# A change to a kernel

A Trainium2 kernel in raw Bass for eight cores. Each change is traced through the code before it is run; then its result is given, and at the end why.

## The inputs

From the reference program:

~~~python
kernel_name = 'mk_adaln_d1_jaxref_1024_30c6e8'
~~~

The reference program's inputs, by name, type and shape, before any split over the cores:

~~~text
L0_attn_hidden_states: float32 [4, 4096, 1024]
L0_attn_position_embeddings: float32 [25, 1024]
L0_attn_Wq: float32 [1024, 1024]
L0_attn_Wk: float32 [1024, 1024]
L0_attn_Wv: float32 [1024, 1024]
L0_attn_Wpost: float32 [1024, 1024]
L0_attn_Wrel: float32 [1024, 1024]
L0_attn_per_dim_scale: float32 [128]
L0_ffn_W_r: float32 [1024, 1024]
L0_ffn_W_k: float32 [1024, 1024]
L0_ffn_W_v: float32 [1024, 1024]
L0_ffn_mu_r: float32 [1024]
L0_ffn_mu_k: float32 [1024]
L0_c: float32 [4, 1024]
L0_wmod: float32 [1024, 6144]
~~~

## The kernel

This version passes the check below. Parts that the changes do not touch are left out, as marked.

~~~python
import numpy as np
import ml_dtypes
import concourse.bass as bass
import concourse.mybir as mybir
from concourse.bass_utils import run_bass_kernel_spmd
from contextlib import ExitStack
F32 = mybir.dt.float32
BF16 = mybir.dt.bfloat16
AF = mybir.ActivationFunctionType
ALU = mybir.AluOpType
bfdt = ml_dtypes.bfloat16
B, S, HID, H, P = 4, 4096, 1024, 8, 25
CH = 12
T = 2064
SH1 = 2040
GROUPS = [[9, 9, 8, 9], [9, 9, 8, 9], [9, 8, 8, 9], [9, 8, 8, 9], [9, 8, 8, 9]]
NTILE = 17
CW = 432
KW = 120
MIR = 112 * 200 + 1024
QS_CONST = float((128.0 ** -0.5) / np.log(2.0))
K_SCALE = float(np.log(1.0 + np.e) / np.log(2.0))
ROWS = [min(128, T - 128 * t) for t in range(NTILE)]
BLK = []
for _gs in GROUPS:
    BLK.append((sum(n for _, n in BLK), CH * sum(_gs)))
GRP = []
# ... lines 28 to 32 left out
LN_HI = [-(-(bt + bn) // 128) for bt, bn in BLK]
FB = [(0, 1, 2), (3, 4, 5), (6, 7, 8), (9, 10, 11), (12, 13, 14), (15, 16)]
STAGE = [("ca", "mod"), ("sa", "mod"), ("wq", "cast"), ("wk", "cast"), ("wv", "cast"), ("wrel", "cast"),
         ("ga", "mod"), ("wpost", "gate"), ("wr", "cast"), ("cb", "mod"), ("sb", "mod"), ("gb", "mod"),
         ("wk2", "cast"), ("wv2", "gate")]
MODCOL = {"sa": 0, "ca": 1, "ga": 2, "sb": 3, "cb": 4, "gb": 5}
LOAD_NO = {n: 8 * i for i, (n, _) in enumerate(STAGE)}
USE_NO = {n: 8 * sum(1 for m, k in STAGE[:i] if k == kind) for i, (n, kind) in enumerate(STAGE)}
SC_AT = [{4: 0, 8: 1, 12: 2, 16: 3}] + [{0: 0, 5: 1, 10: 2, 15: 3}] * 4
DA_AT = [{7: 0, 11: 1, 15: 2, 19: 3}] + [{3: 0, 8: 1, 13: 2, 18: 3}] * 4
BD_AT = [{5: 0, 9: 1, 13: 2, 17: 3}] + [{9: 0, 10: 1, 11: 2, 12: 3}] * 3 + [{}]
LN_AT = [{2: 7, 9: 8, 13: 9}, {2: 10, 7: 11, 12: 12}, {2: 13, 7: 14, 12: 15, 17: 16}, {2: 17, 7: 18, 12: 19}, {}]
POST_AT = [{21: (0,), 22: (1,), 23: (2,)}, {8: (3,), 18: (4,), 23: (5,)}, {8: (6,), 13: (7,), 23: (8,)},
           {8: (9,), 13: (10,), 18: (11,)}, {8: (12,), 13: (13,), 18: (14,), 23: (15, 16)}]
STG_AT = [{2 * i + 2: [("wpost", i)] for i in range(8)},
          {3 * i + j: [(("wr", "cb")[j], i)] for i in range(8) for j in range(2)},
          {**{i: [("sb", i)] for i in range(8)}, **{11 + i: [("gb", i)] for i in range(8)}},
          {**{10 + i: [("wk2", i)] for i in range(8)}, **{18 + i: [("wv2", i)] for i in range(6)}},
          {0: [("wv2", 6)], 1: [("wv2", 7)]}]
ORDER = [(n, c) for n in ("ca", "sa", "wq", "wk", "wv", "wrel", "ga", "wpost") for c in range(8)]
ORDER += [x for b in range(1, 5) for s in sorted(STG_AT[b]) for x in STG_AT[b][s]]
POS = {x: n for n, x in enumerate(ORDER)}
KIND = dict(STAGE)
def unit_of(b, s):
    if b == 0:
        i = {0: 0, 6: 1, 8: 2, 10: 3, 12: 4, 14: 5, 16: 6, 18: 7}.get(s)
        return None if i is None else ("v", 1, i)
    if b < 4:
        return ("qkv"[s // 8], b + 1, s % 8)
    return ("k2", 0, s // 3) if s % 3 == 1 else None
def build_program():
    nc = bass.Bass("TRN2", target_bir_lowering=False)
    x_in = nc.dram_tensor("x_in", [T, HID], F32, kind="ExternalInput").ap()
    w_in = {w: nc.dram_tensor(w, [HID, HID], F32, kind="ExternalInput").ap()
            for w in ("wq", "wk", "wv", "wpost", "wrel", "wr", "wk2", "wv2")}
    wmod_in = nc.dram_tensor("wmod", [HID, 6 * HID], F32, kind="ExternalInput").ap()
    pos_in = nc.dram_tensor("posf", [128, 8 * P], F32, kind="ExternalInput").ap()
    c_in = nc.dram_tensor("cfm", [128, 8], F32, kind="ExternalInput").ap()
    pds_in = nc.dram_tensor("pds", [128, 1], F32, kind="ExternalInput").ap()
    mur_in = nc.dram_tensor("mur", [128, 8], F32, kind="ExternalInput").ap()
    muk_in = nc.dram_tensor("muk", [128, 8], F32, kind="ExternalInput").ap()
    id_in = nc.dram_tensor("ident", [128, 128], BF16, kind="ExternalInput").ap()
    mask_in = nc.dram_tensor("mask", [128, 108], BF16, kind="ExternalInput").ap()
    tm_in = nc.dram_tensor("tmask", [128, 64], BF16, kind="ExternalInput").ap()
    x2d = nc.dram_tensor("x2d", [T, HID], F32, kind="Internal").ap()
    mir = [nc.dram_tensor(f"mir{i}", [1, MIR], BF16, kind="Internal").ap() for i in range(4)]
    out_hbm = nc.dram_tensor("out", [T, HID], F32, kind="ExternalOutput").ap()
    stk = ExitStack()
    e = stk.enter_context
    def sb(name, cols, dt, rows=128):
        return e(nc.sbuf_tensor(name, [rows, cols], dt))
    def sem(name):
        return e(nc.semaphore(name))
    wt = [sb(f"wt{i}", 8192, BF16) for i in range(5)]
    hb = [sb(f"h{i}", 8 * CW, BF16) for i in range(3)]
# ... lines 88 to 91 left out
    st = [sb(f"st{i}", 1024, F32) for i in range(4)]
    xt = [sb(f"xt{i}", 1024, F32) for i in range(3)]
    xc = [sb(f"xc{i}", 1024, F32) for i in range(2)]
    acc, gt = sb("acc", 1024, F32), sb("gate", 1024, F32)
# ... lines 96 to 106 left out
    cTM = sb("c_tm", 64, BF16)
# ... lines 108 to 110 left out
    cS, cTH = sb("c_s", 8, F32), sb("c_th", 8, F32)
    cQ = sb("c_q", 4, F32)
    cRK = sb("c_relk", 200, BF16)
    col = {n: sb("col_" + n, 8, F32) for n in ("ca", "sa", "cb", "sb")}
    PT = e(nc.psum_tensor("PT", [128, 1024], BF16))
    PD = [e(nc.psum_tensor(f"PD{i}", [128, 512], F32)) for i in range(3)]
    PA = [e(nc.psum_tensor(f"PA{i}", [128, 1024], F32)) for i in range(2)]
    FBANK = [p[:, 0:512] for p in PD] + [p[:, 512 * i:512 * i + 512] for p in PA for i in range(2)]
    s_ld = {n: sem("ld_" + n) for n in ("c", "pds", "id", "pos", "mask", "tm", "mur", "muk")}
    s_st = [sem(f"st_full{i}") for i in range(4)]
    s_xt = [sem(f"xt_full{i}") for i in range(3)]
    s_xc = [sem(f"xc_full{i}") for i in range(2)]
    s_xf = [sem(f"x2_full{i}") for i in range(3)]
    s_sx = [sem(f"x2_stored{i}") for i in range(2)]
    s_so = [sem(f"out_stored{i}") for i in range(4)]
    s_mz = sem("mir_zeroed")
    s_ma = [sem(f"mir_full{i}") for i in range(4)]
    s_sh = [sem(f"shx_full{i}") for i in range(3)]
    p_tr, p_col, p_gate = sem("pe_tr"), sem("pe_col"), sem("pe_gate")
    p_q, p_k, p_v, p_rel, p_bd = sem("pe_q"), sem("pe_k"), sem("pe_v"), sem("pe_rel"), sem("pe_bd")
    p_sc, p_dn, p_av, p_po = sem("pe_sc"), sem("pe_dn"), sem("pe_av"), sem("pe_po")
    p_k2, p_r, p_v2 = sem("pe_k2"), sem("pe_r"), sem("pe_v2")
    d_cst, d_seq, d_ve, d_xn, d_he = sem("dv_const"), sem("dv_seq"), sem("dv_vareps"), sem("dv_xn"), sem("dv_hevict")
    d_mod, d_col, d_g0, d_wg, d_k = sem("dv_mod"), sem("dv_col"), sem("dv_gcopy"), sem("dv_wgate"), sem("dv_k")
    d_rel, d_mask, d_nrm, d_po = sem("dv_rel"), sem("dv_mask"), sem("dv_norm"), sem("dv_post")
    d_d, d_xk, d_xr = sem("dv_diff"), sem("dv_xk"), sem("dv_xr")
    d_rv, d_out = sem("dv_rv"), sem("dv_out")
    a_cst, a_cast, a_q, a_v, a_bd = sem("act_const"), sem("act_cast"), sem("act_q"), sem("act_v"), sem("act_bd")
    a_tanh, a_exp, a_ln, a_rc = sem("act_tanh"), sem("act_exp"), sem("act_ln"), sem("act_rcp")
    a_re, a_ka, a_th = sem("act_relu"), sem("act_ka"), sem("act_tanh_r")
    g_pow, g_z = sem("pool_pow"), sem("pool_zero")
    USED = {"cast": a_cast, "mod": d_mod, "gate": d_wg}
    def h3(buf, a, n):
        return buf[:].rearrange("p (c w) -> p c w", c=8)[:, :, a:a + n]
    def xbuf(n):
        if n < NTILE:
            return xt[n % 3], s_xt[n % 3], n // 3
        t = n - NTILE
        if t // 3 % 2 == 0:
            return xt[t % 3], s_xt[t % 3], len([m for m in range(NTILE) if m % 3 == t % 3]) + t // 6
        return (gt, acc, xc[1])[t % 3], s_xf[t % 3], t // 6
    def ln_rows(n):
        return ROWS[n % NTILE]
    def ln_dests(n):
        if n >= NTILE:
            return [(0, 1 + 128 * ((n - NTILE) % 3), 0, ln_rows(n))]
        out = []
        for b in range(5):
            lo, hi = max(128 * n, BLK[b][0] - 12), min(128 * n + ROWS[n], sum(BLK[b]))
            if lo < hi:
                out.append((b, 12 + lo - BLK[b][0], lo - 128 * n, hi - lo))
        return out
    def pt_of(n):
        if n < 4:
            return [PT[:], PA[0][:, 0:512].bitcast(BF16), PA[0][:, 512:1024].bitcast(BF16),
                    PA[1][:, 0:512].bitcast(BF16)][n]
        return PT[:]
    def last_of(t):
        return [i for i, (b, gi, g0, nq) in enumerate(GRP) if BLK[b][0] + g0 < 128 * t + ROWS[t]][-1]
    def f_units():
        for f in range(len(FB)):
            for ot in range(8):
                yield ("k2", f, ot)
            for i in range(len(FB[f])):
                for hf in range(2):
                    yield ("r", f, 2 * i + hf)
            for i in range(len(FB[f])):
                for hf in range(2):
                    yield ("v2", f, 2 * i + hf)
    NCOL = [sum(ROWS[t] for t in ts) for ts in FB]
    BANK = {}
    def tensor(t):
        freed = {}
        count = [0]
        def pd(key, done, value):
            i = count[0] % 3
            count[0] += 1
            if i in freed:
                t.wait_ge(*freed[i])
            freed[i] = (done, value)
            BANK[key] = PD[i]
            return PD[i]
        def transposes(n):
            r = ln_rows(n)
            t.wait_ge(d_xn, n + 1)
            if n >= 4:
                t.wait_ge(d_he, n if n > 4 else 1)
            if n == 0:
                t.wait_ge(s_ld["id"], 16)
            for ct in range(8):
                m = t.transpose(out=pt_of(n)[:, 128 * ct:128 * ct + r], in_=xn[n % 2][0:r, 128 * ct:128 * ct + 128],
                                identity=cID[0:r, 0:r])
            m.then_inc(p_tr, 1)
        def column(i, name):
            t.wait_ge(d_mod, USE_NO[name] + 8)
            if i == 0:
                t.wait_ge(d_cst, 2)
            ps = pd(("col", i), d_col, i + 1)
            for j in range(8):
                m = t.matmul(out=ps[:, j:j + 1], lhsT=acc[:, 128 * j:128 * j + 128], rhs=c1F[:, 0:1],
                             start=True, stop=True)
            m.then_inc(p_col, 1)
        def gate(i, name):
            t.wait_ge(d_mod, USE_NO[name] + 8)
            for hf in range(2):
                ps = pd(("gate", i, hf), d_g0, 2 * i + hf + 1)
                t.matmul(out=ps[:, 0:512], lhsT=c1F[:], rhs=acc[:, 512 * hf:512 * hf + 512],
                         start=True, stop=True).then_inc(p_gate, 1)
        def qk_unit(kind, b, ot):
            bn = BLK[b][1]
            if ot == 0:
                t.wait_ge(d_he, LN_HI[b])
                t.wait_ge(a_cast, USE_NO["w" + kind] + 8)
            if kind == "q":
                ps, w, lo, n, done = pd(("q", b, ot), a_q, 8 * b + ot + 1), wt[0], 12, bn, p_q
            else:
                ps, w, lo, n, done = pd(("k", b, ot), d_k, 8 * b + ot + 1), wt[1], 0, bn + 12, p_k
            for ct in range(8):
                m = t.matmul(out=ps[:, 0:n], lhsT=w[:, 1024 * ct + 128 * ot:1024 * ct + 128 * ot + 128],
                             rhs=hb[b % 3][:, CW * ct + lo:CW * ct + lo + n], start=(ct == 0), stop=(ct == 7))
            m.then_inc(done, 1)
        def v_unit(b, i):
            g0, m, hf = GRP[4 * b + i // 2][2], GRP[4 * b + i // 2][3] + 12, i % 2
            if i == 0:
                t.wait_ge(a_cast, USE_NO["wv"] + 8)
            ps = pd(("v", b, i), a_v, 8 * b + i + 1)
            for ct in range(8):
                mm = t.matmul(out=ps[0:m, 0:512], lhsT=hb[b % 3][:, CW * ct + g0:CW * ct + g0 + m],
                             rhs=wt[2][:, 1024 * ct + 512 * hf:1024 * ct + 512 * hf + 512],
                             start=(ct == 0), stop=(ct == 7))
            mm.then_inc(p_v, 1)
        def relk():
            t.wait_ge(a_cast, USE_NO["wrel"] + 8)
            t.wait_ge(d_cst, 4)
            ps = pd("relk", d_rel, 1)
            for h in range(H):
                for ct in range(8):
                    m = t.matmul(out=ps[:, P * h:P * h + P],
                                 lhsT=wt[4][:, 1024 * ct + 128 * h:1024 * ct + 128 * h + 128],
                                 rhs=cPB[:, P * ct:P * ct + P], start=(ct == 0), stop=(ct == 7))
            m.then_inc(p_rel, 1)
        def bd(gn):
            b, gi, g0, nq = GRP[gn]
            if gi == 0:
                t.wait_ge(a_q, 8 * b + 8)
            if gn == 0:
                t.wait_ge(d_rel, 1)
            ps = pd(("bd", gn), a_bd, gn + 1)
            for h in range(H):
                m = t.matmul(out=ps[0:112, P * h:P * h + P], lhsT=qb[b % 2][:, CW * h + g0:CW * h + g0 + 112],
                             rhs=cRK[:, P * h:P * h + P], start=True, stop=True)
            m.then_inc(p_bd, 1)
        def scores(gn):
            b, gi, g0, nq = GRP[gn]
            kn = nq + 12
            sc, q, k, x = PA[3 * gn % 2], qb[b % 2], kb[b % 2], shx[gn % 3]
            t.wait_ge(d_k, 8 * b + 8)
            t.wait_ge(s_sh[gn % 3], 16 * (gn // 3 + 1))
            if gn:
                t.wait_ge(a_ln, gn)
            else:
                t.wait_ge(d_he, 4)
            for h in range(H):
                o = sc[0:kn, 512 * (h // 4) + nq * (h % 4):512 * (h // 4) + nq * (h % 4) + nq]
                t.matmul(out=o, lhsT=k[:, CW * h + g0:CW * h + g0 + kn],
                         rhs=q[:, CW * h + g0:CW * h + g0 + nq], start=True, stop=False)
                m = t.matmul(out=o, lhsT=x[0:112, :].rearrange("q (k h) -> q h k", h=H)[:, h, 0:kn],
                             rhs=cID[0:112, 0:nq], start=False, stop=True)
# ... lines 279 to 297 left out
        def post(tl):
            r = ROWS[tl]
            t.wait_ge(d_nrm, last_of(tl) + 1)
            t.wait_ge(d_wg, USE_NO["wpost"] + 8)
            for hf in range(2):
                ps = pd(("po", tl, hf), d_po, 2 * tl + hf + 1)
                for h in range(H):
                    m = t.matmul(out=ps[0:r, 0:512], lhsT=avt[tl % 3][:, 128 * h:128 * h + r],
                                 rhs=wt[3][:, 1024 * h + 512 * hf:1024 * h + 512 * hf + 512],
                                 start=(h == 0), stop=(h == 7))
                m.then_inc(p_po, 1)
        def k2_unit(ps, f, ot):
            n = NCOL[f]
            if ot == 0:
                t.wait_ge(d_xk, f + 1)
                t.wait_ge(a_cast, USE_NO["wk2"] + 8)
            for ct in range(8):
                m = t.matmul(out=ps[:, 0:n], lhsT=wt[0][:, 1024 * ct + 128 * ot:1024 * ct + 128 * ot + 128],
                             rhs=qb[1][:, CW * ct:CW * ct + n], start=(ct == 0), stop=(ct == 7))
            m.then_inc(p_k2, 1)
        for n in range(4):
            transposes(n)
        column(0, "ca")
        column(1, "sa")
        for i in range(8):
            qk_unit("q", 0, i)
            if i in (2, 4, 6):
                transposes(3 + i // 2)
        for i in range(8):
            qk_unit("q", 1, i)
        for i in range(16):
            qk_unit("k", i // 8, i % 8)
        relk()
        v_unit(0, 0)
        for gn in range(4):
            bd(gn)
        for i in range(1, 8):
            v_unit(0, i)
# ... lines 336 to 367 left out
        for kind, f, i in f_units():
# ... lines 369 to 381 left out
            else:
# ... lines 383 to 386 left out
                for ct in range(8):
                    m = t.matmul(out=ps[0:r, 0:512], lhsT=src[:, CW * ct + 128 * (i // 2):CW * ct + 128 * (i // 2) + r],
                                 rhs=w[:, 1024 * ct + 512 * hf:1024 * ct + 512 * hf + 512],
                                 start=(ct == 0), stop=(ct == 7))
                m.then_inc(p_r if kind == "r" else p_v2, 1)
            if f < 5 and (kind, i) in (("r", 1), ("r", 3), ("r", 5)):
                n = NTILE + 3 * f + 3 + i // 2
# ... lines 394 to 396 left out
    def vector(v):
        seq = [0]
        def chain(ins):
            seq[0] += 1
            ins.then_inc(d_seq, 1)
        def after():
            v.wait_ge(d_seq, seq[0])
        def stats(n):
            x, full, use = xbuf(n)
            r = ln_rows(n)
            v.wait_ge(full, 16 * (use + 1))
            if n >= 3:
                v.wait_ge(g_pow, n - 2)
            v.bn_stats(out=bst[n % 3][0:r, 0:6], in_=x[0:r, 0:512])
            chain(v.bn_stats(out=bst[n % 3][0:r, 6:12], in_=x[0:r, 512:1024]))
            after()
            chain(v.bn_aggr(out=mv[n % 3][0:r, 0:2], in_=bst[n % 3][0:r, 0:12]))
            after()
            v.tensor_scalar(out=mv[n % 3][0:r, 2:3], in0=mv[n % 3][0:r, 1:2], scalar1=1e-5, scalar2=None,
                            op0=ALU.add).then_inc(d_ve, 1)
        def norm(n):
            x, _, _ = xbuf(n)
            r = ln_rows(n)
            v.wait_ge(g_pow, n + 1)
            if n >= 2:
                v.wait_ge(p_tr, n - 1)
            v.tensor_scalar(out=xn[n % 2][0:r, :], in0=x[0:r, :], scalar1=mv[n % 3][0:r, 0:1],
                            scalar2=mv[n % 3][0:r, 3:4], op0=ALU.subtract, op1=ALU.mult).then_inc(d_xn, 1)
        def evict(n):
            sc, sh = (col["ca"], col["sa"]) if n < NTILE else (col["cb"], col["sb"])
            v.wait_ge(p_tr, n + 1)
            if n in (0, NTILE):
                v.wait_ge(d_col, 2 if n == 0 else 4)
            if n < NTILE and ln_dests(n)[-1][0] >= 3:
                v.wait_ge(p_v, 8 * ln_dests(n)[-1][0] - 16)
            if n == NTILE:
                v.wait_ge(p_v, 32)
            if n > NTILE and n % 3 == NTILE % 3:
                v.wait_ge(d_xr, (n - NTILE) // 3)
            for b, at, lo, m in ln_dests(n):
                for ct in range(8):
                    i = v.tensor_scalar(out=hb[b % 3][:, CW * ct + at:CW * ct + at + m],
                                        in0=pt_of(n)[:, 128 * ct + lo:128 * ct + lo + m],
                                        scalar1=sc[:, ct:ct + 1], scalar2=sh[:, ct:ct + 1],
                                        op0=ALU.mult, op1=ALU.add)
            if n != NTILE - 1:
                i.then_inc(d_he, 1)
                return
            chain(i)
            after()
            w = 12 + T - 8 - BLK[4][0]
            v.tensor_tensor(out=h3(hb[4 % 3], w, 8), in0=h3(hb[4 % 3], w, 8),
                            in1=cTM[:].rearrange("p (c w) -> p c w", c=8), op=ALU.mult).then_inc(d_he, 1)
        def mod(name, ct):
            n = POS[(name, ct)]
            v.wait_ge(s_st[n % 4], 16 * (n // 4 + 1))
            if ct == 0:
                if name in ("sa", "ga", "cb", "sb", "gb"):
                    v.wait_ge(*{"sa": (p_col, 1), "ga": (p_col, 2), "cb": (p_gate, 2), "sb": (p_col, 3),
                                "gb": (p_col, 4)}[name])
                v.tensor_scalar(out=acc[:], in0=st[n % 4][:], scalar1=cS[:, 0:1], scalar2=None,
                                op0=ALU.mult).then_inc(d_mod, 1)
            else:
                v.wait_ge(d_mod, USE_NO[name] + ct)
                v.scalar_tensor_tensor(out=acc[:], in0=st[n % 4][:], scalar=cS[:, ct:ct + 1], in1=acc[:],
                                       op0=ALU.mult, op1=ALU.add).then_inc(d_mod, 1)
        def column(i, name):
            v.wait_ge(p_col, i + 1)
            v.tensor_scalar(out=col[name][:], in0=BANK[("col", i)][:, 0:8],
                            scalar1=1.0 if name[0] == "c" else 0.0, scalar2=None, op0=ALU.add).then_inc(d_col, 1)
        def gate(i, scale):
            for hf in range(2):
                v.wait_ge(p_gate, 2 * i + hf + 1)
                v.tensor_copy(out=gt[:, 512 * hf:512 * hf + 512],
                              in_=BANK[("gate", i, hf)][:, 0:512]).then_inc(d_g0, 1)
            v.wait_ge(d_g0, 2 * i + 2)
            chain(v.scalar_tensor_tensor(out=acc[:], in0=gt[:], scalar=-1.0, in1=gt[:], op0=ALU.mult, op1=ALU.max))
            after()
            chain(v.tensor_scalar(out=acc[:], in0=acc[:], scalar1=0.25, scalar2=scale, op0=ALU.max, op1=ALU.mult))
            chain(v.tensor_scalar(out=gt[:], in0=gt[:], scalar1=0.0, scalar2=2.0, op0=ALU.is_ge, op1=ALU.mult))
            after()
            chain(v.scalar_tensor_tensor(out=gt[:], in0=gt[:], scalar=-1.0, in1=acc[:], op0=ALU.add, op1=ALU.mult))
            after()
        def weight_gate(name, ct):
            n = POS[(name, ct)]
            w = wt[3] if name == "wpost" else wt[1]
            v.wait_ge(s_st[n % 4], 16 * (n // 4 + 1))
            if name == "wv2" and ct == 0:
                v.wait_ge(p_k, 40)
            v.tensor_tensor(out=w[:, 1024 * ct:1024 * ct + 1024], in0=st[n % 4][:], in1=gt[:],
                            op=ALU.mult).then_inc(d_wg, 1)
        def k_evict(b, ot):
            n = BLK[b][1] + 12
            v.wait_ge(p_k, 8 * b + ot + 1)
            if ot == 0 and b >= 2:
                v.wait_ge(p_sc, 4 * b - 4)
            v.tensor_scalar(out=kb[b % 2][:, CW * ot:CW * ot + n], in0=BANK[("k", b, ot)][:, 0:n],
                            scalar1=K_SCALE, scalar2=None, op0=ALU.mult).then_inc(d_k, 1)
        def mask(gn):
            nq = GRP[gn][3]
            m = nq + 12
            w = ex[gn % 2][0:m, 0:8 * nq].rearrange("p (h w) -> p h w", h=H)
            v.wait_ge(a_exp, gn + 1)
            if gn == 0:
                v.wait_ge(s_ld["mask"], 16)
            v.tensor_tensor(out=w, in0=w, in1=cMA[0:m, None, 0:nq].to_broadcast([m, H, nq]),
                            op=ALU.mult).then_inc(d_mask, 1)
        def normalise(gn):
            b, gi, g0, nq = GRP[gn]
# ... lines 506 to 510 left out
            while cur < a0 + nq:
# ... lines 512 to 518 left out
                o = avt[tl % 3][:].rearrange("p (b h w) -> p b h w", b=2, h=4)[:, :, :, at:at + n]
                i = v.tensor_tensor(out=o, in0=i0, in1=i1, op=ALU.mult)
                cur += n
            i.then_inc(d_nrm, 1)
        def post(tl, hf):
            r = ROWS[tl]
            c = slice(512 * hf, 512 * hf + 512)
            v.wait_ge(p_po, 2 * tl + hf + 1)
            v.wait_ge(s_xc[tl % 2], 16 * (tl // 2 + 1))
            v.tensor_tensor(out=xc[tl % 2][0:r, c], in0=BANK[("po", tl, hf)][0:r, 0:512], in1=xc[tl % 2][0:r, c],
                            op=ALU.add).then_inc(d_po, 1)
        def last_column(f):
            v.wait_ge(d_he, NTILE + min(3 * f + 3, NTILE))
            chain(v.tensor_copy(out=pc[f % 2][:].rearrange("p (c w) -> p c w", c=8), in_=h3(hb[0], NCOL[f], 1)))
        def first_column(f):
            if f == 0:
                chain(v.memset(h3(hb[0], 0, 1), 0.0))
            else:
                after()
                chain(v.tensor_copy(out=h3(hb[0], 0, 1), in_=pc[(f - 1) % 2][:].rearrange("p (c w) -> p c w", c=8)))
        def mix_diff(f):
            n = NCOL[f]
            after()
            v.wait_ge(d_he, NTILE + min(3 * f + 3, NTILE))
            if f == 0:
                v.wait_ge(p_v, 24)
            else:
                v.wait_ge(d_xr, f)
            v.tensor_tensor(out=h3(hb[2], 0, n), in0=h3(hb[0], 1, n), in1=h3(hb[0], 0, n),
                            op=ALU.subtract).then_inc(d_d, 1)
        def mix_k(f):
            n = NCOL[f]
            v.wait_ge(d_d, f + 1)
            if f == 0:
                v.wait_ge(p_sc, 16)
            else:
                v.wait_ge(p_k2, 8 * f)
            for ct in range(8):
                i = v.scalar_tensor_tensor(out=qb[1][:, CW * ct:CW * ct + n], in0=hb[2][:, CW * ct:CW * ct + n],
                                           scalar=cMK[:, ct:ct + 1], in1=hb[0][:, CW * ct:CW * ct + n],
                                           op0=ALU.mult, op1=ALU.add)
            i.then_inc(d_xk, 1)
        def mix_r(f):
            n = NCOL[f]
            if f:
                v.wait_ge(p_r, 6 * f)
            for ct in range(8):
                i = v.scalar_tensor_tensor(out=kb[1][:, CW * ct:CW * ct + n], in0=hb[2][:, CW * ct:CW * ct + n],
                                           scalar=cMR[:, ct:ct + 1], in1=hb[0][:, CW * ct:CW * ct + n],
                                           op0=ALU.mult, op1=ALU.add)
            i.then_inc(d_xr, 1)
        def rv(f, i):
            tl, hf = FB[f][i // 2], i % 2
            r, c, y = ROWS[tl], slice(512 * hf, 512 * hf + 512), st[tl % 4]
            v.wait_ge(p_v2, 6 * f + i + 1)
            v.wait_ge(a_th, 6 * f + i + 1)
            v.scalar_tensor_tensor(out=y[0:r, c], in0=y[0:r, c], scalar=1.0, in1=BANK[("v2", f, i)][0:r, 0:512],
                                   op0=ALU.add, op1=ALU.mult).then_inc(d_rv, 1)
            if hf == 1:
                v.wait_ge(d_rv, 6 * f + i + 1)
                v.tensor_tensor(out=y[0:r, :], in0=y[0:r, :], in1=xbuf(NTILE + tl)[0][0:r, :],
                                op=ALU.add).then_inc(d_out, 1)
        v.memset(c1F[:], 1.0).then_inc(d_cst, 1)
        v.memset(c1B[:], 1.0).then_inc(d_cst, 1)
# ... lines 583 to 591 left out
        after()
        v.tensor_scalar(out=cQ[:, 0:1], in0=cQ[:, 3:4], scalar1=QS_CONST, scalar2=None, op0=ALU.mult).then_inc(d_cst, 1)
        v.wait_ge(a_cst, 4)
        v.wait_ge(s_ld["c"], 16)
        chain(v.scalar_tensor_tensor(out=cS[:], in0=cTH[:], scalar=1.0, in1=cC[:], op0=ALU.add, op1=ALU.mult))
        after()
        chain(v.tensor_scalar(out=cS[:], in0=cS[:], scalar1=0.5, scalar2=None, op0=ALU.mult))
        stats(0)
        stats(1)
        norm(0)
        stats(2)
        norm(1)
        mod("ca", 0)
        norm(2)
        for ct in range(1, 8):
            mod("ca", ct)
        stats(3)
        norm(3)
        column(0, "ca")
        for ct in range(8):
            mod("sa", ct)
        column(1, "sa")
        for n in range(4):
            evict(n)
        v.wait_ge(s_ld["tm"], 16)
        for n in (4, 5, 6):
            stats(n)
            norm(n)
            evict(n)
        for i in range(16):
            k_evict(i // 8, i % 8)
        v.wait_ge(p_rel, 1)
        v.tensor_copy(out=cRK[:], in_=BANK["relk"][:, 0:200]).then_inc(d_rel, 1)
        for ct in range(8):
            mod("ga", ct)
# ... lines 627 to 666 left out
        for f in range(6):
# ... lines 668 to 680 left out
            if new:
# ... lines 682 to 684 left out
                mix_k(f + 1)
            for i in range(2 * len(FB[f])):
                rv(f, i)
    def scalar(a):
        def cast(name, ct):
            n = POS[(name, ct)]
            w = {"wq": 0, "wk": 1, "wv": 2, "wrel": 4, "wr": 4, "wk2": 0}[name]
            a.wait_ge(s_st[n % 4], 16 * (n // 4 + 1))
            if name == "wr" and ct == 0:
                a.wait_ge(p_rel, 1)
            if name == "wk2" and ct == 0:
                a.wait_ge(p_q, 40)
            a.copy(out=wt[w][:, 1024 * ct:1024 * ct + 1024], in_=st[n % 4][:]).then_inc(a_cast, 1)
        def q_evict(b, ot):
            n = BLK[b][1]
            a.wait_ge(p_q, 8 * b + ot + 1)
            if b == 0 and ot == 0:
                a.wait_ge(d_cst, 5)
                a.wait_ge(d_seq, 3)
            if b >= 2 and ot == 0:
                a.wait_ge(p_sc, 4 * b - 4)
            a.activation(out=qb[b % 2][:, CW * ot:CW * ot + n], in_=BANK[("q", b, ot)][:, 0:n],
                         func=AF.Identity, scale=cQ[:, 0:1]).then_inc(a_q, 1)
        def v_evict(b, i):
            gn, hf = 4 * b + i // 2, i % 2
            a.wait_ge(p_v, 8 * b + i + 1)
            if gn >= 5:
                a.wait_ge(p_av, gn - 4)
            m = GRP[gn][3] + 12
            a.copy(out=vt[gn % 5][0:m, 512 * hf:512 * hf + 512], in_=BANK[("v", b, i)][0:m, 0:512]).then_inc(a_v, 1)
        def bd_evict(gn):
            a.wait_ge(p_bd, gn + 1)
            if gn >= 2:
                a.wait_ge(s_ma[(gn - 2) % 4], 16 * ((gn - 2) // 4 + 1))
            a.copy(out=bds[gn % 2][0:112, :].rearrange("q (p h) -> q h p", h=H),
                   in_=BANK[("bd", gn)][0:112, 0:200].rearrange("q (h p) -> q h p", h=H)).then_inc(a_bd, 1)
        def two(ps, nq, rows):
            return ps[0:rows, :].rearrange("p (b w) -> p b w", b=2)[:, :, 0:4 * nq]
        def flat(buf, nq, rows):
            return buf[0:rows, 0:8 * nq].rearrange("p (b w) -> p b w", b=2)
        def soft(gn):
            nq = GRP[gn][3]
            a.wait_ge(p_sc, gn + 1)
            sc = two(PA[3 * gn % 2], nq, nq + 12)
            a.activation(out=sc, in_=sc, func=AF.Tanh,
                         scale=1.0 / 50.0).then_inc(a_tanh, 1)
            a.wait_ge(a_tanh, gn + 1)
            if gn >= 2:
                a.wait_ge(p_av, gn - 1)
            a.activation(out=flat(ex[gn % 2], nq, nq + 12), in_=sc, func=AF.Exp,
                         scale=50.0).then_inc(a_exp, 1)
        def invert(gn):
            nq = GRP[gn][3]
            a.wait_ge(p_dn, gn + 1)
            if gn:
                a.wait_ge(d_nrm, gn)
            a.activation(out=flat(rc4, nq, 128), in_=two(PA[(3 * gn + 1) % 2], nq, 128), func=AF.Ln, scale=1.0).then_inc(a_ln, 1)
            a.wait_ge(a_ln, gn + 1)
            a.activation(out=rc4[:, 0:8 * nq], in_=rc4[:, 0:8 * nq], func=AF.Exp, scale=-1.0).then_inc(a_rc, 1)
        def relu2(f, ot):
            n, ps = NCOL[f], BANK[("k2", f, ot)]
            a.wait_ge(p_k2, 8 * f + ot + 1)
            a.activation(out=ps[:, 0:n], in_=ps[:, 0:n], func=AF.Relu, scale=1.0).then_inc(a_re, 1)
            a.wait_ge(a_re, 8 * f + ot + 1)
            if ot == 0 and f == 0:
                a.wait_ge(p_v, 40)
            elif ot == 0:
                a.wait_ge(p_v2, 6 * f)
            a.activation(out=hb[1][:, CW * ot:CW * ot + n], in_=ps[:, 0:n], func=AF.Square, scale=1.0).then_inc(a_ka, 1)
        def r_evict(f, i):
            tl, hf = FB[f][i // 2], i % 2
            r, c = ROWS[tl], slice(512 * hf, 512 * hf + 512)
            a.wait_ge(p_r, 6 * f + i + 1)
            if f == 0 and i == 0:
                a.wait_ge(d_wg, 16)
            if tl >= 4:
                a.wait_ge(s_so[tl % 4], 16 * (tl // 4))
            a.activation(out=st[tl % 4][0:r, c], in_=BANK[("r", f, i)][0:r, 0:512], func=AF.Tanh,
                         scale=0.5).then_inc(a_th, 1)
        a.wait_ge(s_ld["pds"], 16)
        a.activation(out=cQ[:, 0:1], in_=cPD[:], func=AF.Abs, scale=1.0).then_inc(a_cst, 1)
        a.wait_ge(a_cst, 1)
        a.activation(out=cQ[:, 1:2], in_=cQ[:, 0:1], func=AF.Exp, scale=-1.0).then_inc(a_cst, 1)
        a.wait_ge(a_cst, 2)
        a.wait_ge(d_cst, 1)
        a.activation(out=cQ[:, 2:3], in_=cQ[:, 1:2], func=AF.Ln, scale=1.0, bias=c1F[:, 0:1]).then_inc(a_cst, 1)
        a.wait_ge(s_ld["c"], 16)
        a.activation(out=cTH[:], in_=cC[:], func=AF.Tanh, scale=0.5).then_inc(a_cst, 1)
        for ct in range(8):
            cast("wq", ct)
        for i in range(8):
            q_evict(0, i)
            cast("wk", i)
        for i in range(8):
            q_evict(1, i)
            if i >= 4:
                cast("wv", i - 4)
        for i in range(4, 8):
            cast("wv", i)
# ... lines 784 to 814 left out
        def inv_std(n):
            r = ln_rows(n)
            g.wait_ge(d_ve, n + 1)
            g.tensor_tensor(out=mv[n % 3][0:r, 3:4], in0=mv[n % 3][0:r, 2:3], in1=cNH[0:r, :],
                            op=ALU.pow).then_inc(g_pow, 1)
        def mir_write(gn):
            g.wait_ge(a_bd, gn + 1)
            if gn >= 4:
                g.wait_ge(s_sh[(gn - 4) % 3], 16 * ((gn - 4) // 3 + 1))
            g.dma_start(out=bass.AP(mir[gn % 4].tensor, mir[gn % 4].offset, [[200, 112], [1, 200]]),
                        in_=bds[gn % 2][0:112, :]).then_inc(s_ma[gn % 4], 16)
        def shear_load(gn):
            g.wait_ge(s_ma[gn % 4], 16 * (gn // 4 + 1))
            if gn < 4:
                g.wait_ge(s_mz, 64)
            if gn >= 3:
                g.wait_ge(p_sc, gn - 2)
            g.dma_start(out=shx[gn % 3][0:112, :],
                        in_=bass.AP(mir[gn % 4].tensor, mir[gn % 4].offset, [[192, 112], [1, H * KW]])
                        ).then_inc(s_sh[gn % 3], 16)
# ... lines 835 to 858 left out
    def sync(q):
        def const(name, buf, src):
            q.dma_start(out=buf[:], in_=src).then_inc(s_ld[name], 16)
        def load_x(n):
            x, full, _ = xbuf(n)
            if n < NTILE:
                if n >= 3:
                    q.wait_ge(d_xn, n - 2)
                q.dma_start(out=x[0:ROWS[n], :], in_=x_in[128 * n:128 * n + ROWS[n], :]).then_inc(full, 16)
                return
            tl = n - NTILE
            if tl < 3:
                q.wait_ge(d_xn, (16, 17, 15)[tl])
            elif tl < 6:
                q.wait_ge(d_wg, 16)
                if tl == 5:
                    q.wait_ge(s_sx[1], 16 * (15 // 2 + 1))
            else:
                q.wait_ge(d_out, tl - 5)
            q.wait_ge(s_sx[tl % 2], 16 * (tl // 2 + 1))
            q.dma_start(out=x[0:ROWS[tl], :], in_=x2d[128 * tl:128 * tl + ROWS[tl], :]).then_inc(full, 16)
        def stage(n):
            if n >= len(ORDER):
                return
            name, ct = ORDER[n]
            if n >= 4:
                pn, pct = ORDER[n - 4]
                q.wait_ge(USED[KIND[pn]], USE_NO[pn] + pct + 1)
            if KIND[name] == "mod":
                src = wmod_in[128 * ct:128 * ct + 128, 1024 * MODCOL[name]:1024 * MODCOL[name] + 1024]
            else:
                src = w_in[name][128 * ct:128 * ct + 128, :]
            q.dma_start(out=st[n % 4][:], in_=src).then_inc(s_st[n % 4], 16)
        def load_res(tl):
            if tl >= NTILE:
                return
            if tl >= 2:
                q.wait_ge(s_sx[tl % 2], 16 * (tl // 2))
            q.dma_start(out=xc[tl % 2][0:ROWS[tl], :],
                        in_=x_in[128 * tl:128 * tl + ROWS[tl], :]).then_inc(s_xc[tl % 2], 16)
        def store_x2(tl):
            q.wait_ge(d_po, 2 * tl + 2)
            q.dma_start(out=x2d[128 * tl:128 * tl + ROWS[tl], :],
                        in_=xc[tl % 2][0:ROWS[tl], :]).then_inc(s_sx[tl % 2], 16)
        def store_out(tl):
            q.wait_ge(d_out, tl + 1)
            q.dma_start(out=out_hbm[128 * tl:128 * tl + ROWS[tl], :],
                        in_=st[tl % 4][0:ROWS[tl], :]).then_inc(s_so[tl % 4], 16)
        const("c", cC, c_in)
        const("pds", cPD, pds_in)
        load_x(0)
        const("id", cID, id_in)
        const("pos", cPO, pos_in)
        load_x(1)
        load_x(2)
        for n in range(8):
            stage(n)
        load_x(3)
        for n in range(8, 16):
            stage(n)
        for n in range(16, 24):
            stage(n)
        const("tm", cTM, tm_in)
        load_x(4)
        load_x(5)
        load_x(6)
        for n in range(24, 32):
            stage(n)
        const("mask", cMA, mask_in)
        for n in range(32, 48):
            stage(n)
        load_x(7)
        load_x(8)
        load_x(9)
        for n in range(48, 52):
            stage(n)
# ... lines 935 to 938 left out
        for tl in range(2):
# ... lines 940 to 960 left out
        for i in range(4):
            q.wait_ge(s_so[i], 16 * len([tl for tl in range(NTILE) if tl % 4 == i]))
    with nc.Block() as blk:
        blk.tensor(tensor)
# ... lines 965 to 970 left out
_NC_CACHE = None
def _get_nc():
    global _NC_CACHE
    if _NC_CACHE is None:
        _NC_CACHE = build_program()
    return _NC_CACHE
# ... lines 977 to 1020 left out
~~~

## The check

Each version is built for the chip and then run in the instruction-level simulator with its race detector on. The run must end, and the outputs must be finite and agree with the reference within bounds. A version can fail by a data race, a semaphore race, a deadlock, NaN or inf, wrong values, a read of memory that it has not written, or a refusal by the build. The simulator fills memory that was never written with NaN and refuses most reads of bytes that still belong to an earlier tile. The race detector takes semaphore waits and drains, with what follows from them, as order. Queue order serves between TensorE's matmuls and transposes, except in the row-tile case below; on another engine it does not order a compute instruction's write after an earlier compute instruction's read, whatever the distance. It also counts as data races, when nothing orders them, two engines on one PSUM bank and 32-partition quadrant, reads included; two matmuls from different row tiles of one tiling mode into one bank and quadrant; and two Pool instructions in which different Q7 cores both read or both write the same 16 partitions, the cores being counted from each operand's start partition. A wait on an engine's compute instruction covers its earlier compute instructions. Most reads of SBUF or PSUM bytes last written under another tensor's name are refused, padding included.

## Change 1, to the kernel above

~~~diff
--- before.py
+++ after.py
@@ -52,6 +52,7 @@
 ORDER = [(n, c) for n in ("ca", "sa", "wq", "wk", "wv", "wrel", "ga", "wpost") for c in range(8)]
 ORDER += [x for b in range(1, 5) for s in sorted(STG_AT[b]) for x in STG_AT[b][s]]
 POS = {x: n for n, x in enumerate(ORDER)}
+EARLY = 56
 KIND = dict(STAGE)
 def unit_of(b, s):
     if b == 0:
@@ -117,7 +118,7 @@
     PA = [e(nc.psum_tensor(f"PA{i}", [128, 1024], F32)) for i in range(2)]
     FBANK = [p[:, 0:512] for p in PD] + [p[:, 512 * i:512 * i + 512] for p in PA for i in range(2)]
     s_ld = {n: sem("ld_" + n) for n in ("c", "pds", "id", "pos", "mask", "tm", "mur", "muk")}
-    s_st = [sem(f"st_full{i}") for i in range(4)]
+    s_st = [sem(f"st_full{i}") for i in range(8)]
     s_xt = [sem(f"xt_full{i}") for i in range(3)]
     s_xc = [sem(f"xc_full{i}") for i in range(2)]
     s_xf = [sem(f"x2_full{i}") for i in range(3)]
@@ -138,16 +139,26 @@
     a_cst, a_cast, a_q, a_v, a_bd = sem("act_const"), sem("act_cast"), sem("act_q"), sem("act_v"), sem("act_bd")
     a_tanh, a_exp, a_ln, a_rc = sem("act_tanh"), sem("act_exp"), sem("act_ln"), sem("act_rcp")
     a_re, a_ka, a_th = sem("act_relu"), sem("act_ka"), sem("act_tanh_r")
+    d_h0, a_h0 = sem("dv_h0"), sem("act_h0")
     g_pow, g_z = sem("pool_pow"), sem("pool_zero")
     USED = {"cast": a_cast, "mod": d_mod, "gate": d_wg}
     def h3(buf, a, n):
         return buf[:].rearrange("p (c w) -> p c w", c=8)[:, :, a:a + n]
+    stage_buf = [t[:] for t in st] + [wt[3][:, 2048 * i:2048 * i + 2048].bitcast(F32) for i in range(4)]
+    def slot_of(n):
+        return n % 8 if n < EARLY else (n - EARLY) % 4
+    def fill_of(n):
+        return n // 8 + 1 if n < EARLY else EARLY // 8 + (n - EARLY) // 4 + 1
+    def before_in_slot(n):
+        return n - 8 if n < EARLY else (EARLY - 8 + n - EARLY if n < EARLY + 4 else n - 4)
     def xbuf(n):
+        if n == 3:
+            return xc[0], s_xc[0], 0
         if n < NTILE:
-            return xt[n % 3], s_xt[n % 3], n // 3
+            return (xt[n], s_xt[n], 0) if n < 3 else (xt[(n - 4) % 3], s_xt[(n - 4) % 3], (n - 4) // 3 + 1)
         t = n - NTILE
         if t // 3 % 2 == 0:
-            return xt[t % 3], s_xt[t % 3], len([m for m in range(NTILE) if m % 3 == t % 3]) + t // 6
+            return xt[t % 3], s_xt[t % 3], (6, 5, 5)[t % 3] + t // 6
         return (gt, acc, xc[1])[t % 3], s_xf[t % 3], t // 6
     def ln_rows(n):
         return ROWS[n % NTILE]
@@ -194,7 +205,7 @@
             r = ln_rows(n)
             t.wait_ge(d_xn, n + 1)
             if n >= 4:
-                t.wait_ge(d_he, n if n > 4 else 1)
+                t.wait_ge(*((d_he, n - 4) if n > 4 else (a_q, 5)))
             if n == 0:
                 t.wait_ge(s_ld["id"], 16)
             for ct in range(8):
@@ -218,8 +229,8 @@
                          start=True, stop=True).then_inc(p_gate, 1)
         def qk_unit(kind, b, ot):
             bn = BLK[b][1]
-            if ot == 0:
-                t.wait_ge(d_he, LN_HI[b])
+            if ot == 0 and b:
+                t.wait_ge(d_he, LN_HI[b] - 4)
                 t.wait_ge(a_cast, USE_NO["w" + kind] + 8)
             if kind == "q":
                 ps, w, lo, n, done = pd(("q", b, ot), a_q, 8 * b + ot + 1), wt[0], 12, bn, p_q
@@ -268,8 +279,6 @@
             t.wait_ge(s_sh[gn % 3], 16 * (gn // 3 + 1))
             if gn:
                 t.wait_ge(a_ln, gn)
-            else:
-                t.wait_ge(d_he, 4)
             for h in range(H):
                 o = sc[0:kn, 512 * (h // 4) + nq * (h % 4):512 * (h // 4) + nq * (h % 4) + nq]
                 t.matmul(out=o, lhsT=k[:, CW * h + g0:CW * h + g0 + kn],
@@ -319,14 +328,47 @@
             transposes(n)
         column(0, "ca")
         column(1, "sa")
-        for i in range(8):
-            qk_unit("q", 0, i)
-            if i in (2, 4, 6):
-                transposes(3 + i // 2)
+        qp = [pd(("q", 0, i), a_q, i + 1) for i in range(3)]
+        qp += [PA[1][:, 512:1024], PT[:].bitcast(F32), PA[0][:, 0:512], PA[0][:, 512:1024], PA[1][:, 0:512]]
+        def q_first(ct, ots):
+            for ot in ots:
+                m = t.matmul(out=qp[ot][:, 0:BLK[0][1]], lhsT=wt[0][:, 1024 * ct + 128 * ot:1024 * ct + 128 * ot + 128],
+                             rhs=hb[0][:, CW * ct + 12:CW * ct + 12 + BLK[0][1]], start=(ct == 0), stop=(ct == 7))
+                BANK[("q", 0, ot)] = qp[ot]
+                if ct == 7:
+                    m.then_inc(p_q, 1)
+        for ct in range(3):
+            t.wait_ge(d_h0, ct + 1)
+            t.wait_ge(a_h0, ct + 1)
+            t.wait_ge(a_cast, USE_NO["wq"] + ct + 1)
+            q_first(ct, range(4))
+        t.wait_ge(d_h0, 12)
+        t.wait_ge(a_h0, 12)
+        for ct in range(3):
+            q_first(ct, range(4, 8))
+        for ct in range(3, 8):
+            t.wait_ge(a_cast, USE_NO["wq"] + ct + 1)
+            q_first(ct, range(8))
+        kp = [pd(("k", 0, i), d_k, i + 1) for i in range(3)]
+        kp += [PA[0][:, 0:512], PA[0][:, 512:1024], PA[1][:, 0:512], PA[1][:, 512:1024]]
+        for ct in range(8):
+            t.wait_ge(a_cast, USE_NO["wk"] + ct + 1)
+            for ot in range(7):
+                if ct == 0 and ot >= 3:
+                    t.wait_ge(a_q, (6, 7, 8, 4)[ot - 3])
+                m = t.matmul(out=kp[ot][:, 0:BLK[0][1] + 12],
+                             lhsT=wt[1][:, 1024 * ct + 128 * ot:1024 * ct + 128 * ot + 128],
+                             rhs=hb[0][:, CW * ct:CW * ct + BLK[0][1] + 12], start=(ct == 0), stop=(ct == 7))
+                BANK[("k", 0, ot)] = kp[ot]
+                if ct == 7:
+                    m.then_inc(p_k, 1)
+            if ct in (3, 5, 7):
+                transposes(4 + ct // 2 - 1)
+        qk_unit("k", 0, 7)
         for i in range(8):
             qk_unit("q", 1, i)
-        for i in range(16):
-            qk_unit("k", i // 8, i % 8)
+        for i in range(8):
+            qk_unit("k", 1, i)
         relk()
         v_unit(0, 0)
         for gn in range(4):
@@ -422,11 +464,15 @@
                 v.wait_ge(p_tr, n - 1)
             v.tensor_scalar(out=xn[n % 2][0:r, :], in0=x[0:r, :], scalar1=mv[n % 3][0:r, 0:1],
                             scalar2=mv[n % 3][0:r, 3:4], op0=ALU.subtract, op1=ALU.mult).then_inc(d_xn, 1)
+        def h0_evict(op, n, ct, part):
+            b, at, lo, m = ln_dests(n)[part]
+            return op(out=hb[b % 3][:, CW * ct + at:CW * ct + at + m], in0=pt_of(n)[:, 128 * ct + lo:128 * ct + lo + m],
+                      scalar1=col["ca"][:, ct:ct + 1], scalar2=col["sa"][:, ct:ct + 1], op0=ALU.mult, op1=ALU.add)
         def evict(n):
             sc, sh = (col["ca"], col["sa"]) if n < NTILE else (col["cb"], col["sb"])
             v.wait_ge(p_tr, n + 1)
-            if n in (0, NTILE):
-                v.wait_ge(d_col, 2 if n == 0 else 4)
+            if n == NTILE:
+                v.wait_ge(d_col, 4)
             if n < NTILE and ln_dests(n)[-1][0] >= 3:
                 v.wait_ge(p_v, 8 * ln_dests(n)[-1][0] - 16)
             if n == NTILE:
@@ -449,16 +495,16 @@
                             in1=cTM[:].rearrange("p (c w) -> p c w", c=8), op=ALU.mult).then_inc(d_he, 1)
         def mod(name, ct):
             n = POS[(name, ct)]
-            v.wait_ge(s_st[n % 4], 16 * (n // 4 + 1))
+            v.wait_ge(s_st[slot_of(n)], 16 * fill_of(n))
             if ct == 0:
                 if name in ("sa", "ga", "cb", "sb", "gb"):
                     v.wait_ge(*{"sa": (p_col, 1), "ga": (p_col, 2), "cb": (p_gate, 2), "sb": (p_col, 3),
                                 "gb": (p_col, 4)}[name])
-                v.tensor_scalar(out=acc[:], in0=st[n % 4][:], scalar1=cS[:, 0:1], scalar2=None,
+                v.tensor_scalar(out=acc[:], in0=stage_buf[slot_of(n)], scalar1=cS[:, 0:1], scalar2=None,
                                 op0=ALU.mult).then_inc(d_mod, 1)
             else:
                 v.wait_ge(d_mod, USE_NO[name] + ct)
-                v.scalar_tensor_tensor(out=acc[:], in0=st[n % 4][:], scalar=cS[:, ct:ct + 1], in1=acc[:],
+                v.scalar_tensor_tensor(out=acc[:], in0=stage_buf[slot_of(n)], scalar=cS[:, ct:ct + 1], in1=acc[:],
                                        op0=ALU.mult, op1=ALU.add).then_inc(d_mod, 1)
         def column(i, name):
             v.wait_ge(p_col, i + 1)
@@ -480,10 +526,12 @@
         def weight_gate(name, ct):
             n = POS[(name, ct)]
             w = wt[3] if name == "wpost" else wt[1]
-            v.wait_ge(s_st[n % 4], 16 * (n // 4 + 1))
+            v.wait_ge(s_st[slot_of(n)], 16 * fill_of(n))
+            if name == "wpost" and ct == 0:
+                v.wait_ge(a_cast, USE_NO["wrel"] + 8)
             if name == "wv2" and ct == 0:
                 v.wait_ge(p_k, 40)
-            v.tensor_tensor(out=w[:, 1024 * ct:1024 * ct + 1024], in0=st[n % 4][:], in1=gt[:],
+            v.tensor_tensor(out=w[:, 1024 * ct:1024 * ct + 1024], in0=stage_buf[slot_of(n)], in1=gt[:],
                             op=ALU.mult).then_inc(d_wg, 1)
         def k_evict(b, ot):
             n = BLK[b][1] + 12
@@ -524,11 +572,11 @@
             r = ROWS[tl]
             c = slice(512 * hf, 512 * hf + 512)
             v.wait_ge(p_po, 2 * tl + hf + 1)
-            v.wait_ge(s_xc[tl % 2], 16 * (tl // 2 + 1))
+            v.wait_ge(s_xc[tl % 2], 16 * (tl // 2 + 2 - tl % 2))
             v.tensor_tensor(out=xc[tl % 2][0:r, c], in0=BANK[("po", tl, hf)][0:r, 0:512], in1=xc[tl % 2][0:r, c],
                             op=ALU.add).then_inc(d_po, 1)
         def last_column(f):
-            v.wait_ge(d_he, NTILE + min(3 * f + 3, NTILE))
+            v.wait_ge(d_he, NTILE - 4 + min(3 * f + 3, NTILE))
             chain(v.tensor_copy(out=pc[f % 2][:].rearrange("p (c w) -> p c w", c=8), in_=h3(hb[0], NCOL[f], 1)))
         def first_column(f):
             if f == 0:
@@ -539,7 +587,7 @@
         def mix_diff(f):
             n = NCOL[f]
             after()
-            v.wait_ge(d_he, NTILE + min(3 * f + 3, NTILE))
+            v.wait_ge(d_he, NTILE - 4 + min(3 * f + 3, NTILE))
             if f == 0:
                 v.wait_ge(p_v, 24)
             else:
@@ -599,20 +647,28 @@
         stats(0)
         stats(1)
         norm(0)
+        mod("ca", 0)
         stats(2)
         norm(1)
-        mod("ca", 0)
+        mod("ca", 1)
+        stats(3)
         norm(2)
-        for ct in range(1, 8):
+        mod("ca", 2)
+        norm(3)
+        for ct in range(3, 8):
             mod("ca", ct)
-        stats(3)
-        norm(3)
         column(0, "ca")
         for ct in range(8):
             mod("sa", ct)
         column(1, "sa")
-        for n in range(4):
-            evict(n)
+        v.wait_ge(d_col, 2)
+        v.wait_ge(p_tr, 4)
+        for ct in range(8):
+            for n in (0, 1):
+                i = h0_evict(v.tensor_scalar, n, ct, 0)
+            i.then_inc(d_h0, 1)
+        for ct in range(4):
+            h0_evict(v.tensor_scalar, 3, ct, 1).then_inc(d_h0, 1)
         v.wait_ge(s_ld["tm"], 16)
         for n in (4, 5, 6):
             stats(n)
@@ -689,12 +745,12 @@
         def cast(name, ct):
             n = POS[(name, ct)]
             w = {"wq": 0, "wk": 1, "wv": 2, "wrel": 4, "wr": 4, "wk2": 0}[name]
-            a.wait_ge(s_st[n % 4], 16 * (n // 4 + 1))
+            a.wait_ge(s_st[slot_of(n)], 16 * fill_of(n))
             if name == "wr" and ct == 0:
                 a.wait_ge(p_rel, 1)
             if name == "wk2" and ct == 0:
                 a.wait_ge(p_q, 40)
-            a.copy(out=wt[w][:, 1024 * ct:1024 * ct + 1024], in_=st[n % 4][:]).then_inc(a_cast, 1)
+            a.copy(out=wt[w][:, 1024 * ct:1024 * ct + 1024], in_=stage_buf[slot_of(n)]).then_inc(a_cast, 1)
         def q_evict(b, ot):
             n = BLK[b][1]
             a.wait_ge(p_q, 8 * b + ot + 1)
@@ -770,7 +826,22 @@
         a.activation(out=cQ[:, 2:3], in_=cQ[:, 1:2], func=AF.Ln, scale=1.0, bias=c1F[:, 0:1]).then_inc(a_cst, 1)
         a.wait_ge(s_ld["c"], 16)
         a.activation(out=cTH[:], in_=cC[:], func=AF.Tanh, scale=0.5).then_inc(a_cst, 1)
+        def h0_evict(n, ct, part):
+            b, at, lo, m = ln_dests(n)[part]
+            return a.activation(out=hb[b % 3][:, CW * ct + at:CW * ct + at + m],
+                                in_=pt_of(n)[:, 128 * ct + lo:128 * ct + lo + m], func=AF.Identity,
+                                scale=col["ca"][:, ct:ct + 1], bias=col["sa"][:, ct:ct + 1])
+        cast("wq", 0)
+        a.wait_ge(d_col, 2)
+        a.wait_ge(p_tr, 4)
         for ct in range(8):
+            h0_evict(2, ct, 0)
+            h0_evict(3, ct, 0).then_inc(a_h0, 1)
+            if ct in (1, 4):
+                cast("wq", (ct + 2) // 3)
+        for ct in range(4, 8):
+            h0_evict(3, ct, 1).then_inc(a_h0, 1)
+        for ct in range(3, 8):
             cast("wq", ct)
         for i in range(8):
             q_evict(0, i)
@@ -862,13 +933,13 @@
         def load_x(n):
             x, full, _ = xbuf(n)
             if n < NTILE:
-                if n >= 3:
-                    q.wait_ge(d_xn, n - 2)
+                if n >= 4:
+                    q.wait_ge(d_xn, n - 3 if n < 7 else n - 2)
                 q.dma_start(out=x[0:ROWS[n], :], in_=x_in[128 * n:128 * n + ROWS[n], :]).then_inc(full, 16)
                 return
             tl = n - NTILE
             if tl < 3:
-                q.wait_ge(d_xn, (16, 17, 15)[tl])
+                q.wait_ge(d_xn, (17, 15, 16)[tl])
             elif tl < 6:
                 q.wait_ge(d_wg, 16)
                 if tl == 5:
@@ -881,19 +952,21 @@
             if n >= len(ORDER):
                 return
             name, ct = ORDER[n]
-            if n >= 4:
-                pn, pct = ORDER[n - 4]
+            if n >= 8:
+                pn, pct = ORDER[before_in_slot(n)]
                 q.wait_ge(USED[KIND[pn]], USE_NO[pn] + pct + 1)
             if KIND[name] == "mod":
                 src = wmod_in[128 * ct:128 * ct + 128, 1024 * MODCOL[name]:1024 * MODCOL[name] + 1024]
             else:
                 src = w_in[name][128 * ct:128 * ct + 128, :]
-            q.dma_start(out=st[n % 4][:], in_=src).then_inc(s_st[n % 4], 16)
+            q.dma_start(out=stage_buf[slot_of(n)], in_=src).then_inc(s_st[slot_of(n)], 16)
         def load_res(tl):
             if tl >= NTILE:
                 return
             if tl >= 2:
                 q.wait_ge(s_sx[tl % 2], 16 * (tl // 2))
+            elif tl == 0:
+                q.wait_ge(d_xn, 4)
             q.dma_start(out=xc[tl % 2][0:ROWS[tl], :],
                         in_=x_in[128 * tl:128 * tl + ROWS[tl], :]).then_inc(s_xc[tl % 2], 16)
         def store_x2(tl):
@@ -911,18 +984,16 @@
         const("pos", cPO, pos_in)
         load_x(1)
         load_x(2)
-        for n in range(8):
+        load_x(3)
+        for n in range(24):
             stage(n)
-        load_x(3)
-        for n in range(8, 16):
-            stage(n)
-        for n in range(16, 24):
-            stage(n)
-        const("tm", cTM, tm_in)
         load_x(4)
         load_x(5)
+        for n in range(24, 28):
+            stage(n)
         load_x(6)
-        for n in range(24, 32):
+        const("tm", cTM, tm_in)
+        for n in range(28, 32):
             stage(n)
         const("mask", cMA, mask_in)
         for n in range(32, 48):
~~~

### Trace

1. The hunks, in order.
   - `EARLY = 56` is a module constant. `s_st` grows from 4 to 8 semaphores, and `d_h0`, `a_h0` are new.
   - `stage_buf`, `slot_of`, `fill_of` and `before_in_slot` define eight staging slots; slots 4 to 7 are F32 views of `wt[3]`.
   - `xbuf` puts tile 3 in `xc[0]` and renumbers `xt` fills.
   - In `tensor`: changed waits in `transposes` and `qk_unit`, a wait dropped in `scores`, plus block-0 q and k loops over `ct` using PD, PT and PA banks.
   - In `vector`: `h0_evict`, an `evict` wait, slot indices in `mod` and `weight_gate`, an `s_xc` count in `post`, `d_he` offsets of -4, and a reordered prologue.
   - In `scalar`: slot indices in `cast`, and ACT evictions of tiles 2 and 3.
   - In `sync`: `load_x`, `stage`, `load_res` and the load order.

2. Staging slots. `ORDER` holds ca 0-7, sa 8-15, wq 16-23, wk 24-31, wv 32-39, wrel 40-47, ga 48-55, wpost 56-63.
   - n=8 reuses slot 0 after n=0, with fill 2. n=55 is in slot 7 with fill 7.
   - n=56 is in slot 0; `before_in_slot` gives 48 and the fill is 56//8 + 0 + 1 = 8, following the seven fills n=0,8,...,48. n=60 gives 56 and fill 9.
   - Each reload waits for the consumer of the previous fill, so two fills of one semaphore are never in flight together. The counts agree.

3. Does `weight_gate("wpost", 0)` overwrite staging data in `wt[3]` still being read?
   - ACT reads of wrel n=44..47 are closed by `v.wait_ge(a_cast, USE_NO["wrel"] + 8)`, which is 24+8=32.
   - The DVE reads of ga 4..7 precede the PE gate matmul, which waits on `d_mod`, and DVE `gate` waits `p_gate` before making the new `gt`. The order therefore passes through PE and back.
   - Each view is 2048 BF16 = 4096 bytes = 1024 F32, inside a 16384-byte row. No overlap is left open.

4. x buffers. `xt[0]` holds n=0,4,7,10,13,16, six fills; `xt[1]` holds 1,5,8,11,14; `xt[2]` holds 2,6,9,12,15. That matches `(6, 5, 5)`.
   - n=4 waits d_xn 1, n=6 waits 3, n=7 waits 5 (tile 4), and n=16 waits 14 (tile 13).
   - The reload waits 17, 15, 16 match the last tiles 16, 14, 15.
   - `xc[0]`: tile 3 brings 16 and `load_res(0)` brings 32 after d_xn 4. `post` asks 32, 16, 48, 32 for tl 0..3.

5. `stats(3)` now comes before `norm(2)`. It writes `mv[0]`, which `norm(0)` read. Same-engine queue order does not close that, but `stats(2)` stands between them, and its `after()` waits on a DVE instruction later than `norm(0)`. `g_pow` 1 covers the Pool read. The order of `inv_std` calls is in a partly left out Pool body, so nothing is concluded from it.

6. Prologue progress. SP issues x0 to x3 and stages 0..23 before x4.
   - Stage 23 needs d_mod 16, which needs PE's first column, which needs only ca and x0..x3.
   - Stages 24-27 need wq casts 0..3, and ACT reaches those without `tm`.
   - DVE waits for `tm` only after its h0 evictions. The printed lines form no cycle.

7. Banks of the first four transposes, from `pt_of`: tile 0 is PT, tile 1 is `PA[0][:, 0:512]`, tile 2 is `PA[0][:, 512:1024]`, tile 3 is `PA[1][:, 0:512].bitcast(BF16)`. Each is 1024 BF16 = 2048 bytes, one whole bank over 128 partitions.

8. Which engine reads which bank in the h0 evictions?
   - DVE, after `v.wait_ge(d_col, 2)` and `v.wait_ge(p_tr, 4)`, reads tiles 0 and 1 for eight `ct`. It then runs `for ct in range(4): h0_evict(v.tensor_scalar, 3, ct, 1)`.
   - ACT, after the same two waits, reads `h0_evict(2, ct, 0)` and `h0_evict(3, ct, 0)` for eight `ct`, then `h0_evict(3, ct, 1)` for `ct` 4..7.
   - Tile 3 spans rows 384..511. BLK[0] is (0, 420) and BLK[1] starts at 420, so part 0 is rows 384..419 (36 columns) and part 1 is rows 408..511 (104 columns). Both parts exist.
   - So DVE and ACT both read the tile-3 bank, `PA[1][:, 0:512]`, on all four quadrants.

9. Does anything order those reads? The DVE sequence from its first h0 eviction to the fourth part-1 eviction has no wait on `a_h0` or any ACT semaphore; between the two loops there is no wait at all. ACT's sequence holds only the `s_st` waits inside `cast("wq", 1)` and `cast("wq", 2)`, which come from DMA loads that do not follow the DVE tile-3 reads: stages 17 and 18 wait on `d_mod`.
   - The joint `d_h0` 12 / `a_h0` 12 waits sit on PE and order later matmuls, not DVE against ACT.
   - The column split (`ct` 0..3 against 4..7) is no help, because the bank is the unit. The Trainium skill's PSUM page says two engines on one bank and quadrant collide even when both read, and even at disjoint columns.
   - The pair is unordered: DVE part-1 `ct` 0 against ACT `h0_evict(3, 0, 0)` and its successors.

10. Remaining places. In the q loop, PD2 is free, PD0 and PD1 wait `d_col` 1 and 2, and `PA[1][:, 512:1024]` is a bank nobody else is reading then. The other four outputs are written after d_h0 12 and a_h0 12, so the transposed data has been read.
   - The k loop waits a_q 6, 7, 8, 4 for the PA banks of q 5, 6, 7, 3. These match.
   - `transposes(4)` waits a_q 5, the eviction of q 4 from PT. `transposes(5)` waits d_he 1, from `evict(4)`, and `transposes(6)` waits d_he 2.
   - `NTILE - 4` in the `d_he` waits reflects the four tiles that no longer increment it.
   - Dropping the d_he 4 wait in `scores` is covered by the h0 waits earlier on PE.

11. Weighing. Slots, fills, x buffers and k/q banks are consistent, and the operands look legal. The one fault is the tile-3 PSUM bank shared by VectorE and ScalarE with no semaphore between them. It holds on every schedule, because it rests on missing order rather than timing, and it lies in the prologue. The forecast is that the race detector reports a data race on `PA[1]`, first bank.

Verdict before the run: it fails with a data race (chance of passing: 4 in 100).

### Result

The version failed with a data race.

~~~text
PsumBankConflict: PSUM bank conflict (core 0): DVE READ(PA1) and the earlier Activation READ(PA1) both use PSUM bank 6, partitions 0-31, and nothing orders them: the earlier instruction is Activation instruction #21 and engine DVE is only synchronized with Activation instructions through #4.
Prior Instruction I-5436 : ACT Activation out=[dt.bfloat16@h0_set+2988:[[3456, 128], [1, 36]]] in=[dt.bfloat16@PA1_set+768:[[2048, 128], [1, 36]], dt.float32@col_sa_set+6:[[8, 128], [1, 1]], dt.float32@col_ca_set+6:[[8, 128], [1, 1]], 0] func=ActivationFunctionType.Identity  update:S[act_h0]++1
Current Instruction I-3984 : DVE TensorScalarPtr out=[dt.bfloat16@h1_set:[[3456, 128], [1, 104]]] in=[dt.bfloat16@PA1_set+24:[[2048, 128], [1, 104]], dt.float32@col_ca_set:[[8, 128], [1, 1]], dt.float32@col_sa_set:[[8, 128], [1, 1]]] op0=AluOpType.mult reverse0=False op1=AluOpType.add reverse1=False apply_transpose=False is_tensor_scalar_addr=False is_scalar_tensor_tensor=False is_tensor_tensor_scan=False negate_second_output=False  update:S[dv_h0]++1
~~~

## Trying a fix

Steps 8 and 9 already found this: the message's bank 6 is tile 3's `PA[1][:, 0:512]`. Activation #21 is the part-0 read for `ct` 3 (source offset 768, scalar column 6 in the message), and the DVE read is part 1, `ct` 0. VectorE must wait until ScalarE has finished there.

~~~diff
--- before.py
+++ after.py
@@ -668,4 +668,5 @@
                 i = h0_evict(v.tensor_scalar, n, ct, 0)
             i.then_inc(d_h0, 1)
+        v.wait_ge(a_h0, 12)
         for ct in range(4):
             h0_evict(v.tensor_scalar, 3, ct, 1).then_inc(d_h0, 1)
~~~

`a_h0` reaches 12 only after ScalarE's last tile-3 read, eight part-0 and four part-1 increments, so VectorE enters the bank alone. No cycle appears: ScalarE needs only `d_col` 2, `p_tr` 4 and staged wq 0 to 2, all independent of the delayed reads. PE still waits for both counts of 12 before reusing the bank. The remaining risk is a later fault that the first report hid, perhaps in a left-out part. Chance of passing: 86 in 100.

The patched version passed the check.

The run confirms that `v.wait_ge(a_h0, 12)` closes the race and brings no deadlock in the simulator; the patched version was not run on a chip. It cures the fault, keeps the split, and gives up the two engines' overlap on tile 3, holding VectorE's later work back too. Corrections: "`ct` 3" should be `ct` 6, since 768 = 128 * 6. "needs only" omits `s_ld["pds"]`, `s_ld["c"]` and `d_cst` 1.

## Why change 1 failed

The deciding rule, in the check's text and the Trainium skill's PSUM page, is by bank and 32-partition quadrant, reads included. Before the change VectorE alone evicted all four tiles through `evict(n)`.

A chip can be harmed too: the page measures ScalarE-read with VectorE-read raising `PSUM_COLLISION` when they overlap, with wrong data mostly returned. This kernel on a chip: not run.

The trace in hindsight. Steps 8 and 9 decided it, and they hold.

In step 6, "needs only ca and x0..x3" leaves out the constants `c`, `pds`, `id` and `pos`; SP issues all four before stage 0, so the step's conclusion stands.

In step 5 the `mv[0]` write of `stats(3)` also comes after that call's own `after()`, which closes the same hazard.

The patched version keeps the staging slots, fills, x buffers and reordered prologue, which settles those for the simulator, and step 5's left-out Pool order with them.

To carry over. When two engines use PSUM, as when the eviction of one tile is split between VectorE and ScalarE, check that they share no bank and 32-partition quadrant, or that waits or drains order them; disjoint columns and reads on both sides do not help.
